# A change to a kernel

A Trainium2 kernel in Tile. Each change is traced through the code before it is run; then its result is given, and at the end why.

## The inputs

From the reference program:

~~~python
kernel_name = 'mk_gnn_preln_d1_gnn_r8_07dfc9'
def setup_inputs(seed: int=0):
    np.random.seed(seed)
    _w = jnp.asarray
    def _rec_inputs():
        import jax
        import jax.numpy as jnp
        _gk = jax.random.key(seed)
        x = -8.776e-05 + 1 * jax.random.normal(jax.random.fold_in(_gk, 1), (2500, 256), jnp.float32)
        src = jax.random.randint(jax.random.fold_in(_gk, 2), (80000,), 0, 2500, jnp.int32)
        dst = jax.random.randint(jax.random.fold_in(_gk, 3), (80000,), 0, 2500, jnp.int32)
        _o = jnp.argsort(dst, stable=True)
        src = src[_o]
        dst = dst[_o]
        return (x, src, dst)
    x, src, dst = _rec_inputs()
    def _L0_gnn_setup():
        import jax, jax.numpy as jnp
        import numpy as np
        N = 2500
        E = 40000
        DIN = 256
        DOUT = 256
        L = 3
        def _edge_conv(x, src, dst, W, b):
            xi = x[dst]
            xj = x[src]
            m = jnp.concatenate([xi, xj - xi], axis=-1) @ W + b
            s = jax.ops.segment_sum(m, dst, num_segments=N)
            cnt = jax.ops.segment_sum(jnp.ones((dst.shape[0],), m.dtype), dst, num_segments=N)
            return s / jnp.maximum(cnt, 1.0)[:, None]
        key = jax.random.key(seed)
        ks = jax.random.split(key, 4 + 2 * L)
        x = jax.random.normal(ks[0], (N, DIN), dtype=jnp.float32)
        edge_index = jax.random.randint(ks[1], (2, E), 0, N, dtype=jnp.int64)
        scale = 0.05
        inp = {'x': x, 'edge_index': edge_index}
        din = DIN
        for l in range(L):
            inp[f'W{l}'] = jax.random.normal(ks[2 + l], (2 * din, DOUT), dtype=jnp.float32) * scale
            inp[f'b{l}'] = jnp.zeros((DOUT,), dtype=jnp.float32)
            din = DOUT
        cat_dim = DIN + L * DOUT
        inp['Wf'] = jax.random.normal(ks[2 + L], (cat_dim, DOUT), dtype=jnp.float32) * scale
        inp['bf'] = jnp.zeros((DOUT,), dtype=jnp.float32)
        return inp
    _L0_gnn_all = _L0_gnn_setup()
    _L0_gnn_in = {k: v for k, v in _L0_gnn_all.items() if k in ('W0', 'b0', 'W1', 'b1', 'W2', 'b2', 'Wf', 'bf')}
    del _L0_gnn_all
    return {'x': x, 'src': src, 'dst': dst, 'L0_gnn_W0': _L0_gnn_in['W0'], 'L0_gnn_b0': _L0_gnn_in['b0'], 'L0_gnn_W1': _L0_gnn_in['W1'], 'L0_gnn_b1': _L0_gnn_in['b1'], 'L0_gnn_W2': _L0_gnn_in['W2'], 'L0_gnn_b2': _L0_gnn_in['b2'], 'L0_gnn_Wf': _L0_gnn_in['Wf'], 'L0_gnn_bf': _L0_gnn_in['bf']}
~~~

## The kernel

This version passes the check below. Parts that the changes do not touch are left out, as marked.

~~~python
from contextlib import ExitStack
import concourse.bass as bass
import concourse.tile as tile
from concourse import mybir
from concourse.masks import make_identity
from concourse._compat import with_exitstack
F32 = mybir.dt.float32
I32 = mybir.dt.int32
AF = mybir.ActivationFunctionType
OP = mybir.AluOpType
PSUM = bass.MemoryType.PSUM
DRAM = bass.MemoryType.DRAM
@with_exitstack
def general(ctx: ExitStack, tc: tile.TileContext, x, src, dst, Ws, bs, Wf, bf, out):
    nc = tc.nc
    P = 128
    N, D = x.shape
    E = src.shape[0]
    NT = (N + P - 1) // P
    NP = NT * P
    LAST = N - (NT - 1) * P
    L = len(Ws)
    DC = D // P
# ... lines 24 to 26 left out
    EB = J * P
    G = 512
    NG = NP // G
    TG = G // P
# ... lines 31 to 33 left out
    assert E == NCH * P and NCH == NB * J and NP % G == 0 and NT % KL == 0 and EB < BIG
    assert CELLS + EB < 2 ** 24
    const = ctx.enter_context(tc.tile_pool(name="const", bufs=1))
    dram = ctx.enter_context(tc.tile_pool(name="dram", bufs=1, space=DRAM))
    ps_big = ctx.enter_context(tc.tile_pool(name="ps_big", bufs=2, space=PSUM))
    ps_one = ctx.enter_context(tc.tile_pool(name="ps_one", bufs=1, space=PSUM))
    ps_mix = ctx.enter_context(tc.tile_pool(name="ps_mix", bufs=2, space=PSUM))
    work = ctx.enter_context(tc.tile_pool(name="work", bufs=2))
    at = dram.tile([CELLS + EB, 1], F32, name="at")
    build = ctx.enter_context(ExitStack())
    bpool = build.enter_context(tc.tile_pool(name="build", bufs=1))
    bwork = build.enter_context(tc.tile_pool(name="bwork", bufs=3))
    src_i = bpool.tile([P, NCH], I32, name="src_i")
    dst_i = bpool.tile([P, NCH], I32, name="dst_i")
# ... lines 48 to 56 left out
    ident = const.tile([P, P], F32, name="ident")
    make_identity(nc, ident)
    ones = const.tile([P, 1], F32, name="ones")
    nc.vector.memset(ones, 1.0)
    acc = const.tile([P, NT, D], F32, name="acc")
    nc.vector.memset(acc[:, NT - 1, :], 0.0)
    xr = x[0:(NT - 1) * P, :].rearrange("(k p) d -> p k d", p=P)
    for a in range(0, NT - 1, KL):
        b = min(a + KL, NT - 1)
        nc.scalar.dma_start(acc[:, a:b, :], xr[:, a:b, :])
    nc.scalar.dma_start(acc[:LAST, NT - 1, :], x[(NT - 1) * P:N, :])
    def row_of(v, name):
        t = const.tile([P, D], F32, name=name)
        nc.scalar.dma_start(t, bass.AP(tensor=v.tensor, offset=v.offset, ap=[[0, P], [1, D]]))
        return t
    wf_sb = const.tile([P, (L + 1) * DC, D], F32, name="wf_sb")
    nc.scalar.dma_start(wf_sb, Wf.rearrange("(c p) d -> p c d", p=P))
    bf_sb = row_of(bf, "bf_sb")
    w_sb, b_sb = [], []
    for l in range(L):
        w = const.tile([P, 2 * DC, D], F32, name=f"w{l}")
        nc.scalar.dma_start(w, Ws[l].rearrange("(c p) d -> p c d", p=P))
        w_sb.append(w)
        b_sb.append(row_of(bs[l], f"b{l}"))
    order = bpool.tile([P, EB], I32, name="order")
    nc.gpsimd.iota(order, pattern=[[1, EB]], base=0, channel_multiplier=-1)
    spare_i = bpool.tile([P, J], I32, name="spare_i")
    nc.gpsimd.iota(spare_i, pattern=[[P, J]], base=CELLS, channel_multiplier=1)
# ... lines 85 to 87 left out
    for j in range(J):
        nc.vector.tensor_scalar(weight[:, j, :], order, float(j * P), BIG, op0=OP.is_lt, op1=OP.mult)
        nc.vector.tensor_scalar(weight[:, j, :], weight[:, j, :], 1.0, None, op0=OP.add)
    key = bpool.tile([P, NCH], F32, name="key")
    nc.vector.scalar_tensor_tensor(key, src_i, float(NP), dst_i, op0=OP.mult, op1=OP.add)
    past = bpool.tile([P, NB, J], F32, name="past")
    for j in range(J):
        nc.vector.tensor_scalar(past[:, :, j], key.rearrange("p (b j) -> p b j", j=J)[:, :, j],
                                spare[:, j:j + 1], None, op0=OP.subtract)
# ... lines 97 to 102 left out
    def count_block(b):
        row = ps_big.tile([P, 2, G], F32, name="big").rearrange("p a n -> p (a n)")
        for j in range(J):
            c = b * J + j
            nc.tensor.transpose(row[:, j * P:(j + 1) * P], key[:, c:c + 1].to_broadcast([P, P]), ident)
        found = bwork.tile([P, J], F32, name="found")
        for j in range(J):
            c = b * J + j
            junk = bwork.tile([P, EB], F32, name="junk", bufs=1)
            nc.vector.scalar_tensor_tensor(junk, row[:, :EB], key[:, c:c + 1], weight[:, j, :],
                                           op0=OP.is_equal, op1=OP.mult, accum_out=found[:, j:j + 1])
        cell = bwork.tile([P, J], F32, name="cell")
        nc.vector.scalar_tensor_tensor(cell, found, BIG, past[:, b, :], op0=OP.is_lt, op1=OP.mult)
        cell_i = bwork.tile([P, J], I32, name="cell_i")
        nc.vector.tensor_add(cell_i, cell, spare)
        adds = []
        for j in range(J):
            d = nc.gpsimd.indirect_dma_start(
                out=at[:, :], out_offset=bass.IndirectOffsetOnAxis(ap=cell_i[:, j:j + 1], axis=0),
                in_=found[:, j:j + 1], in_offset=None, compute_op=OP.add)
# ... lines 123 to 125 left out
            adds.append(d)
        latest[:] = adds
    h = [const.tile([P, NT, D], F32, name=f"h{i}") for i in range(2)]
    hT = const.tile([P, DC, NP], F32, name="hT")
    def take(l, t):
        ht = h[l % 2][:, t, :]
        pt = ps_one.tile([P, DC, P], F32, name="pt")
        for c in range(DC):
            nc.tensor.transpose(pt[:, c, :], ht[:, c * P:(c + 1) * P], ident)
        nc.scalar.copy(hT[:, :, t * P:(t + 1) * P], pt)
        pf = ps_one.tile([P, D], F32, name="pf")
        for c in range(DC):
            nc.tensor.matmul(pf, hT[:, c, t * P:(t + 1) * P], wf_sb[:, l * DC + c, :],
                             start=(c == 0), stop=(c == DC - 1))
        nc.vector.tensor_add(acc[:, t, :], acc[:, t, :], pf)
        if l == L:
            n = P if t < NT - 1 else LAST
            nc.scalar.dma_start(out[t * P:t * P + n, :], acc[:n, t, :])
    def normalize(t):
        stats = work.tile([P, 6], F32, name="stats")
        nc.vector.bn_stats(stats, acc[:, t, :])
        mv = work.tile([P, 2], F32, name="mv")
        nc.vector.bn_aggr(mv, stats)
        rs = work.tile([P, 1], F32, name="rs")
        nc.vector.tensor_scalar(rs, mv[:, 1:2], 1e-5, None, op0=OP.add)
        nc.scalar.activation(rs, rs, AF.Sqrt)
        nc.vector.reciprocal(rs, rs)
        n = work.tile([P, D], F32, name="n")
        nc.vector.tensor_scalar(n, acc[:, t, :], mv[:, 0:1], rs, op0=OP.subtract, op1=OP.mult)
        nc.scalar.activation(h[0][:, t, :], n, AF.Relu)
        nc.vector.tensor_add(acc[:, t, :], acc[:, t, :], bf_sb)
    wd = [const.tile([P, DC, D], F32, name=f"wd{l}") for l in range(L)]
    for b in range(NB):
        count_block(b)
        if b == 0:
            for l in range(L):
                nc.vector.tensor_sub(wd[l], w_sb[l][:, :DC, :], w_sb[l][:, DC:, :])
        if b < NT:
            normalize(b)
            take(0, b)
    build.close()
    counts = at[0:CELLS, :].rearrange("(k p n) o -> p k (n o)", p=P, n=NP)
    stream = ctx.enter_context(tc.tile_pool(name="stream", bufs=4))
    some = const.tile([P, NT], F32, name="some")
    share = const.tile([P, NT], F32, name="share")
    def group(l, g):
        hl, hn = h[l % 2], h[(l + 1) % 2]
        pa = ps_big.tile([P, 2, G], F32, name="big")
        if l == 0:
            total = work.tile([P, G], F32, name="total")
        for q in range(0, NT, KL):
            a = stream.tile([P, KL, G], F32, name="a")
            behind(nc.sync.dma_start(a, counts[:, q:q + KL, g * G:(g + 1) * G]))
            for k in range(q, q + KL):
                for c in range(DC):
                    nc.tensor.matmul(pa[:, c, :], hl[:, k, c * P:(c + 1) * P], a[:, k - q, :],
                                     start=(k == 0), stop=(k == NT - 1))
                if l == 0:
                    if k == 0:
                        nc.vector.tensor_copy(total, a[:, 0, :])
                    else:
                        nc.vector.tensor_add(total, total, a[:, k - q, :])
        agg = work.tile([P, DC, G], F32, name="agg")
        nc.vector.tensor_copy(agg[:, 0, :], pa[:, 0, :])
        nc.scalar.copy(agg[:, 1, :], pa[:, 1, :])
        if l == 0:
            pc = ps_one.tile([P, D], F32, name="pf")
            for s in range(TG):
                nc.tensor.matmul(pc[:, s:s + 1], total[:, s * P:(s + 1) * P], ones, start=True, stop=True)
            ts = slice(g * TG, (g + 1) * TG)
            nc.vector.tensor_scalar(some[:, ts], pc[:, :TG], 1.0, None, op0=OP.min)
            nc.vector.tensor_scalar(share[:, ts], pc[:, :TG], 1.0, None, op0=OP.max)
            nc.vector.reciprocal(share[:, ts], share[:, ts])
        for s in range(TG):
            t = g * TG + s
            pm = ps_mix.tile([P, 2, D], F32, name="pm")
            for c in range(DC):
                nc.tensor.matmul(pm[:, 0, :], hT[:, c, t * P:(t + 1) * P], wd[l][:, c, :],
                                 start=(c == 0), stop=(c == DC - 1))
            for c in range(DC):
                nc.tensor.matmul(pm[:, 1, :], agg[:, c, s * P:(s + 1) * P], w_sb[l][:, DC + c, :],
                                 start=(c == 0), stop=(c == DC - 1))
            m = work.tile([P, D], F32, name="m")
            nc.vector.tensor_add(m, pm[:, 0, :], b_sb[l])
            nc.vector.scalar_tensor_tensor(m, pm[:, 1, :], share[:, t:t + 1], m, op0=OP.mult, op1=OP.add)
            nc.scalar.activation(hn[:, t, :], m, AF.Relu, scale=some[:, t:t + 1])
            take(l + 1, t)
    for l in range(L):
        for g in range(NG):
# ... lines 215 to 220 stand in the diff
        pass
def weave(one, n_one, two, n_two):
    i = j = 0
    while one is not None or two is not None:
        if two is None or (one is not None and i * n_two <= j * n_one):
            if next(one, DONE) is DONE:
                one = None
            i += 1
        else:
            if next(two, DONE) is DONE:
                two = None
            j += 1
def chain(*its):
    for it in its:
        yield from it
@with_exitstack
# ... lines 237 to 242 stand in the diff
    NT = (N + P - 1) // P
    NP = NT * P
    LAST = N - (NT - 1) * P
    L = len(Ws)
    DC = D // P
    R = E // P
    W = 6
    CH = 2
    S = 8
    CAP = CH * P
    NW = (N + W - 1) // W
    NV = NW * W
# ... lines 255 to 263 stand in the diff
    assert E == P * R and NV <= NP and BW * NB <= 512 and G <= 512 and CAP <= 256
    assert E + P < 2 ** 24 and NV - (NT - 1) * P <= PAD < P and D == DC * P
    const = ctx.enter_context(tc.tile_pool(name="const", bufs=1))
    dram = ctx.enter_context(tc.tile_pool(name="wdram", bufs=1, space=DRAM))
    ps_agg = ctx.enter_context(tc.tile_pool(name="ps_agg", bufs=2, space=PSUM))
    ps = ctx.enter_context(tc.tile_pool(name="ps", bufs=4, space=PSUM))
    wpool = ctx.enter_context(tc.tile_pool(name="wpool", bufs=2))
    hot = ctx.enter_context(tc.tile_pool(name="hot", bufs=2))
    def bank():
        return ps.tile([P, 512], F32, name="bank")
    def two_banks():
        return ps_agg.tile([P, DC, 512], F32, name="pa")
    acc = const.tile([P, NT, D], F32, name="acc")
    hT = const.tile([P, DC, NP], F32, name="hT")
    zh = const.tile([P, NT, D], F32R, name="zh")
    zl = const.tile([P, NT, D], F32R, name="zl")
    key_m = const.tile([P, NW, CH, 4], BF16, name="key_m")
    key_n = const.tile([P, NW, CH, 4], BF16, name="key_n")
    away = const.tile([P, WG, CAP], BF16, name="away")
    cnt = const.tile([P, NV], BF16, name="cnt")
    share = const.tile([P, NT], F32, name="share")
    brow = const.tile([P, L, D], F32, name="brow")
    bf_sb = const.tile([P, D], F32, name="bf_sb")
    ident = const.tile([P, P], F32, name="ident")
    ones = const.tile([P, 1], F32, name="ones")
# ... lines 289 to 300 stand in the diff
    SP.dma_start(first_i, dst.rearrange("(p c) -> p c", p=P)[:, 0:1])
    DVE.memset(acc[:, NT - 1, :], 0.0)
    xr = x[0:(NT - 1) * P, :].rearrange("(k p) d -> p k d", p=P)
    def load_x(queue, a, b):
# ... lines 305 to 327 stand in the diff
    lim_i = pp.tile([P, WG], I32, name="lim_i")
    POOL.iota(lim_i, pattern=[[P * W, WG]], base=0, channel_multiplier=W)
# ... lines 330 to 342 stand in the diff
    blk = pp.tile([P, WG], F32, name="blk")
    blk_i = pp.tile([P, WG], I32, name="blk_i")
    base = pp.tile([P, WG], F32, name="base")
    start_f = pp.tile([P, WG], F32, name="start_f")
    start_i = pp.tile([P, WG], I32, name="start_i")
    first = pp.tile([P, 1], F32, name="first")
    dst_rows = dst.rearrange("(p c) -> p c", p=P)
    src_e = src.rearrange("(e o) -> e o", o=1)
    dst_e = dst.rearrange("(e o) -> e o", o=1)
# ... lines 352 to 399 stand in the diff
        pt = bank()
        for q, k in enumerate((km, kn)):
            for j in range(CH):
                PE.transpose(pt[:, q * CAP + j * P:q * CAP + (j + 1) * P], k[:, j * P:(j + 1) * P], ident)
        for q, to in enumerate((key_m, key_n)):
            ACT.copy(to[:, i * P:i * P + n, :, :].rearrange("p n j r -> p j n r"),
                     pt[:, q * CAP:(q + 1) * CAP].rearrange("p (j n) -> p j n", j=CH)[:, :, :n]
# ... lines 407 to 419 stand in the diff
        part = deg_dram[i * PW:min((i + 1) * PW, NV)]
        ACT.dma_start(cnt[:, i * PW:min((i + 1) * PW, NV)],
                     bass.AP(tensor=part.tensor, offset=part.offset, ap=[[0, P], [1, min(PW, NV - i * PW)]]))
        yield
    def shares():
        cnt_n = hot.tile([P, NT], BF16, name="cnt_n")
        ACT.dma_start(cnt_n, deg_dram[0:NP].rearrange("(t p) -> p t", p=P))
        found = hot.tile([P, 1], F32, name="found")
        DVE.reduce_sum(found, deg.rearrange("p i c -> p (i c)"), axis=mybir.AxisListType.X)
        pf = bank()
        PE.matmul(pf[0:1, 0:1], found, ones, start=True, stop=True)
        DVE.tensor_scalar(missing, pf[0:1, 0:1], float(E), None, op0=OP.not_equal)
        yield
        some = hot.tile([P, NT], F32, name="some")
        DVE.tensor_scalar(share, cnt_n, 1.0, None, op0=OP.max)
        DVE.reciprocal(share, share)
        DVE.tensor_scalar(some, cnt_n, 1.0, None, op0=OP.min)
        DVE.tensor_mul(share, share, some)
        yield
    mv = pp.tile([P, NT, 2], F32, name="mv")
    rs = pp.tile([P, NT], F32, name="rs")
    off = pp.tile([P, NT], F32, name="off")
    def stats(b):
# ... lines 443 to 463 stand in the diff
                 pt[:, :, :D].rearrange("p i (c n) -> p i c n", c=DC))
    def nodes_split(l, t):
        pz = bank()
        for c in range(DC):
            PE.matmul(pz[:, :D], hT[:, c, t * P:(t + 1) * P], ws[l][1][:, c, :],
                      start=(c == 0), stop=(c == DC - 1))
        sc = share[:, t:t + 1]
        if t == NT - 1:
            zf = hot.tile([P, D], F32, name="zf")
            if l:
                DVE.scalar_tensor_tensor(zf, pz[:, :D], sc, brow[:, l, :], op0=OP.mult, op1=OP.add)
            else:
                DVE.tensor_add(zf, pz[:, :D], brow[:, l, :])
            ACT.copy(zh[:, t, :], zf)
            DVE.tensor_sub(zl[:, t, :], zf, zh[:, t, :].bitcast(F32))
        elif l:
# ... lines 480 to 508 stand in the diff
            one_m = hot.tile([P, BW * CH, P], BF16, name="one_m")
            one_n = hot.tile([P, BW * CH, NB], BF16, name="one_n")
            k = nb * CH
            for one, iota, keys_, m in ((one_m, iota_m, key_m, P), (one_n, iota_n, key_n, NB)):
                DVE.tensor_tensor(
                    one[:, :k, :].rearrange("p k (m r) -> p k m r", r=4),
                    iota.rearrange("p (m r) -> p m r", r=4).unsqueeze(1).to_broadcast([P, k, m // 4, 4]),
                    keys_[:, ws_, :, :].rearrange("p w j r -> p (w j) r").unsqueeze(2).to_broadcast([P, k, m // 4, 4]),
                    op=OP.is_equal)
            pb = bank()
            for w in range(nb):
                for j in range(CH):
                    PE.matmul(pb[:, w * NB:(w + 1) * NB], one_m[:, w * CH + j, :], one_n[:, w * CH + j, :],
                              start=(j == 0), stop=(j == CH - 1))
            ACT.copy(
# ... lines 524 to 529 stand in the diff
    def load_a(g):
        a = new_a(g)
        n = group_of(g)[1]
        SP.dma_start(a[:, :, :n].bitcast(F32), a_dram[g][:, :, :n])
        return a
# ... lines 535 to 555 stand in the diff
    stats(0)
    next(find)
    scales(0)
# ... lines 559 to 642 stand in the diff
                del tiles[g]
                tiles[groups[j + 2]] = load_a(groups[j + 2])
    for t in range(NT):
        final(L, t)
def gnn_kernel(tc: tile.TileContext, x, src, dst, Ws, bs, Wf, bf, out):
    nc = tc.nc
    with tc.tile_pool(name="flag", bufs=1) as flag:
        missing = flag.tile([1, 1], I32, name="missing")
        by_windows(tc, x, src, dst, Ws, bs, Wf, bf, out, missing)
        again = nc.values_load(missing, min_val=0, max_val=1)
        with tc.If(again > 0):
            general(tc, x, src, dst, Ws, bs, Wf, bf, out)
_LAYERS = 3
_INS = ["x", "src", "dst"] + [f"L0_gnn_{n}{l}" for l in range(_LAYERS) for n in "Wb"] + ["L0_gnn_Wf", "L0_gnn_bf"]
def kernel(**inputs):
    import numpy as _np
    import concourse.bacc as _bacc
    import concourse.tile as _tile
    from concourse import mybir as _mybir
    from concourse.bass_utils import run_bass_kernel_spmd as _run
    nc = _bacc.Bacc("TRN2", target_bir_lowering=False, num_devices=1)
    arrays, aps = {}, {}
    for name in _INS:
        a = _np.ascontiguousarray(inputs[name])
        arrays[f"in_{name}_dram"] = a
        aps[name] = nc.dram_tensor(f"in_{name}_dram", a.shape, _mybir.dt.from_np(a.dtype), kind="ExternalInput").ap()
    shape = tuple(inputs["x"].shape)
    out = nc.dram_tensor("out_0_dram", shape, _mybir.dt.float32, kind="ExternalOutput").ap()
    with _tile.TileContext(nc) as tc:
        gnn_kernel(tc, aps["x"], aps["src"], aps["dst"],
                   [aps[f"L0_gnn_W{l}"] for l in range(_LAYERS)], [aps[f"L0_gnn_b{l}"] for l in range(_LAYERS)],
                   aps["L0_gnn_Wf"], aps["L0_gnn_bf"], out)
    r = _run(nc, [arrays], core_ids=[0])
    return r.results[0]["out_0_dram"]
~~~

## The check

Each version is built for the chip and then run in the instruction-level simulator with its race detector on. The run must end, and the outputs must be finite and agree with the reference within bounds. A version can fail by a data race, a semaphore race, a deadlock, NaN or inf, wrong values, a read of memory that it has not written, or a refusal by the build. The simulator fills memory that was never written with NaN and refuses most reads of bytes that still belong to an earlier tile. Tile gives a tile its slot at its first write; tiles of one tag take their slots in the order in which the code first writes them, while other ready work may be reordered; a deadlock over slots is found when the kernel is built.

## Change 1, to the kernel above

~~~diff
--- before.py
+++ after.py
@@ -215,6 +215,14 @@
             group(l, g)
 F32R = mybir.dt.float32r
 BF16 = mybir.dt.bfloat16
+class InOrder:
+    def __init__(self, tc, engine):
+        self.tc, self.engine = tc, engine
+    def __getattr__(self, name):
+        call = getattr(self.engine, name)
+        def ordered(*args, **kwargs):
+            return self.tc.keep_in_program_order(call(*args, **kwargs))
+        return ordered
 DONE = object()
 def run(it):
     for _ in it:
@@ -237,6 +245,7 @@
 def by_windows(ctx: ExitStack, tc: tile.TileContext, x, src, dst, Ws, bs, Wf, bf, out, missing):
     nc = tc.nc
     PE, DVE, ACT, POOL, SP = nc.tensor, nc.vector, nc.scalar, nc.gpsimd, nc.sync
+    DVEo = InOrder(tc, DVE)
     P = 128
     N, D = x.shape
     E = src.shape[0]
@@ -255,9 +264,11 @@
     WG = (NW + P - 1) // P
     NB = NT * W
     BW = 4
-    GW = 84
-    G = GW * W
-    NG = (NV + G - 1) // G
+    GWS = [42]
+    while sum(GWS) < NW:
+        GWS.append(min(84, NW - sum(GWS)))
+    G = max(GWS) * W
+    NG = len(GWS)
     FAR = 1024.0
     PAD = 96
     assert NP * FAR < 2 ** 24 and W <= S and NT * S <= 256
@@ -289,12 +300,15 @@
     iota_m = const.tile([P, P], BF16, name="iota_m")
     iota_n = const.tile([P, NB], BF16, name="iota_n")
     deg = const.tile([P, WG, W], F32, name="deg")
+    gsum = const.tile([P, WG, W + 2], F32, name="gsum")
+    nc_ = const.tile([P, W + 2], F32, name="nc_")
     deg_b = const.tile([P, WG, W], BF16, name="deg_b")
     lim = const.tile([P, WG], F32, name="lim")
     a_dram = [dram.tile([P, NT, G], F32, name=f"a_dram{g}") for g in range(NG)]
     deg_dram = dram.tile([WG * P * W], BF16, name="deg_dram")
-    apools = [ctx.enter_context(tc.tile_pool(name="apool0", bufs=1))]
+    apools = [None, ctx.enter_context(tc.tile_pool(name="apool1", bufs=1))]
     pre = ctx.enter_context(ExitStack())
+    apool_s = pre.enter_context(tc.tile_pool(name="apool_s", bufs=1))
     pp = pre.enter_context(tc.tile_pool(name="pre", bufs=1))
     pw = pre.enter_context(tc.tile_pool(name="prework", bufs=2))
     first_i = pp.tile([P, 1], I32, name="first_i")
@@ -305,23 +319,24 @@
         queue.dma_start(acc[:, a:min(b, NT - 1), :], xr[:, a:min(b, NT - 1), :])
         if b == NT:
             queue.dma_start(acc[:LAST, NT - 1, :], x[(NT - 1) * P:N, :])
-    batches = [(0, 2), (2, 6), (6, 12), (12, NT)]
-    load_x(ACT, *batches[0])
-    load_x(SP, *batches[1])
-    load_x(ACT, *batches[2])
+    batches = [(0, 2), (2, 6), (6, 8), (8, 14), (14, NT)]
+    chunks = [(0, 2), (2, 6), (6, 12), (12, NT)]
+    load_x(ACT, *chunks[0])
+    load_x(SP, *chunks[1])
+    load_x(ACT, *chunks[2])
     ws = [None] * L
     wfs = [None] * (L + 1)
-    def load_w(l):
-        wt = wpool.tile([P, DC, D], F32, name="wt")
-        wb = wpool.tile([P, DC, D], F32, name="wb")
-        SP.dma_start(wb, Ws[l][D:2 * D, :].rearrange("(c p) d -> p c d", p=P))
-        SP.dma_start(wt, Ws[l][0:D, :].rearrange("(c p) d -> p c d", p=P))
-        ws[l] = wt, wb
+    def load_wb(l):
+        ws[l] = wpool.tile([P, DC, D], F32, name="wt"), wpool.tile([P, DC, D], F32, name="wb")
+        SP.dma_start(ws[l][1], Ws[l][D:2 * D, :].rearrange("(c p) d -> p c d", p=P))
+    def load_wt(l):
+        SP.dma_start(ws[l][0], Ws[l][0:D, :].rearrange("(c p) d -> p c d", p=P))
     def load_wf(l):
         wfs[l] = wpool.tile([P, DC, D], F32, name="wf")
         SP.dma_start(wfs[l], Wf[l * D:(l + 1) * D, :].rearrange("(c p) d -> p c d", p=P))
-    load_w(0)
-    load_x(SP, *batches[3])
+    load_wb(0)
+    load_x(SP, *chunks[3])
+    load_wt(0)
     load_wf(0)
     SP.dma_start(bf_sb, bass.AP(tensor=bf.tensor, offset=bf.offset, ap=[[0, P], [1, D]]))
     make_identity(nc, ident)
@@ -330,13 +345,17 @@
     im_i = pp.tile([P, NT * S], I32, name="im_i")
     POOL.iota(im_i, pattern=[[1, NT * S]], base=0, channel_multiplier=0)
     POOL.memset(brow, 0.0)
-    POOL.memset(deg, 0.0)
+    nc_i = pp.tile([P, W + 2], I32, name="nc_i")
+    POOL.iota(nc_i, pattern=[[-1, W + 2]], base=1, channel_multiplier=0)
     for l in range(L):
         SP.dma_start(brow[PAD:PAD + 1, l, :], bs[l].rearrange("(o d) -> o d", o=1))
-    load_w(1)
-    load_wf(1)
+    for l in (1,):
+        load_wb(l)
+        load_wt(l)
+        load_wf(l)
     DVE.memset(ones, 1.0)
-    DVE.tensor_copy(lim, lim_i)
+    DVEo.tensor_copy(lim, lim_i)
+    DVEo.tensor_copy(nc_, nc_i)
     warm = pp.tile([P, 1], F32, name="warm")
     ACT.activation(warm, ones, AF.Sqrt)
     below = pp.tile([P, WG], F32, name="below")
@@ -352,48 +371,52 @@
     rows, edges = [None] * WG, [None] * WG
     def search_rows():
         row = bank()
-        DVE.tensor_copy(first, first_i)
+        DVEo.tensor_copy(first, first_i)
         PE.matmul(row[:, :P], first.to_broadcast([P, P]), ident, start=True, stop=True)
         yield
         for i in range(WG):
             junk = pw.tile([P, P], BF16, name="junk0")
-            DVE.tensor_scalar(junk, row[:, :P], lim[:, i:i + 1], None, op0=OP.is_lt, op1=OP.add,
+            DVEo.tensor_scalar(junk, row[:, :P], lim[:, i:i + 1], None, op0=OP.is_lt, op1=OP.add,
                               accum_out=below[:, i:i + 1])
-        DVE.tensor_scalar(blk, below, -1.0, 0.0, op0=OP.add, op1=OP.max)
-        DVE.tensor_copy(blk_i, blk)
-        for i in range(WG):
-            rows[i] = pp.tile([P, R], I32, name=f"rows{i}")
-            POOL.indirect_dma_start(
-                out=rows[i], out_offset=None, in_=dst_rows,
-                in_offset=bass.IndirectOffsetOnAxis(ap=blk_i[:, i:i + 1], axis=0))
-        yield
-    def search(i):
-        junk = pw.tile([P, R], BF16, name="junk1")
+        DVEo.tensor_scalar(blk, below, -1.0, 0.0, op0=OP.add, op1=OP.max)
+        DVEo.tensor_copy(blk_i, blk)
+        for i in range(2):
+            get_rows(i)
+        yield
+    def get_rows(i):
+        rows[i] = pw.tile([P, R], I32, name="rows")
+        POOL.indirect_dma_start(
+            out=rows[i], out_offset=None, in_=dst_rows,
+            in_offset=bass.IndirectOffsetOnAxis(ap=blk_i[:, i:i + 1], axis=0))
+    def search(i, DVE=DVE):
+        junk = pp.tile([P, R], BF16, name="junk1")
         DVE.tensor_scalar(junk, rows[i], lim[:, i:i + 1], None, op0=OP.is_lt, op1=OP.add,
                           accum_out=base[:, i:i + 1])
         DVE.scalar_tensor_tensor(start_f[:, i:i + 1], blk[:, i:i + 1], float(R), base[:, i:i + 1],
                                  op0=OP.mult, op1=OP.add)
         DVE.tensor_scalar(start_i[:, i:i + 1], start_f[:, i:i + 1], float(E - CAP), None, op0=OP.min)
-        es = pp.tile([P, CAP], I32, name=f"es{i}")
-        ed = pp.tile([P, CAP], I32, name=f"ed{i}")
+        es = pw.tile([P, CAP], I32, name="es")
+        ed = pw.tile([P, CAP], I32, name="ed")
         for t, of in ((ed, dst_e), (es, src_e)):
             POOL.indirect_dma_start(
                 out=t, out_offset=None, in_=of,
                 in_offset=bass.IndirectOffsetOnAxis(ap=start_i[:, i:i + 1], axis=0))
         edges[i] = es, ed
+        if i + 2 < WG:
+            get_rows(i + 2)
     def keys(i):
         n = min(P, NW - i * P)
         es, ed = edges[i]
         DVE.tensor_scalar(away[:, i, :], ed, lim[:, i:i + 1], None, op0=OP.subtract)
-        lo_i = pw.tile([P, CAP], I32, name="lo_i")
+        lo_i = pp.tile([P, CAP], I32, name="lo_i")
         DVE.tensor_scalar(lo_i, es, P - 1, None, op0=OP.bitwise_and)
-        km = pw.tile([P, CAP], F32, name="km")
+        km = pp.tile([P, CAP], F32, name="km")
         ACT.copy(km, lo_i)
-        hi_i = pw.tile([P, CAP], I32, name="hi_i")
+        hi_i = pp.tile([P, CAP], I32, name="hi_i")
         DVE.tensor_scalar(hi_i, es, ~(P - 1), 4, op0=OP.bitwise_and, op1=OP.logical_shift_right)
-        near = pw.tile([P, CAP], F32, name="near")
+        near = pp.tile([P, CAP], F32, name="near")
         DVE.tensor_scalar(near, away[:, i, :], 0.0, float(W - 1), op0=OP.max, op1=OP.min)
-        kn = pw.tile([P, CAP], F32, name="kn")
+        kn = pp.tile([P, CAP], F32, name="kn")
         DVE.scalar_tensor_tensor(kn, near, FAR, hi_i, op0=OP.mult, op1=OP.add)
         DVE.scalar_tensor_tensor(kn, away[:, i, :], 1.0 - FAR, kn, op0=OP.mult, op1=OP.add)
         yield
@@ -407,13 +430,13 @@
                      .unsqueeze(3).to_broadcast([P, CH, n, 4]))
         yield
     def degrees(i):
-        n = min(P, NW - i * P)
-        for c in range(W):
+        for q in range(W + 2):
             junk = hot.tile([P, CAP], BF16, name="junk2")
-            DVE.tensor_scalar(junk[:n], away[:n, i, :], float(c), None, op0=OP.is_equal, op1=OP.add,
-                              accum_out=deg[:n, i, c:c + 1])
-            if c % 2:
+            ACT.activation(junk, away[:, i, :], AF.Relu, bias=nc_[:, q:q + 1], accum_out=gsum[:, i, q:q + 1])
+            if q % 2:
                 yield
+        DVE.scalar_tensor_tensor(deg[:, i, :], gsum[:, i, 1:W + 1], -2.0, gsum[:, i, 0:W], op0=OP.mult, op1=OP.add)
+        DVE.tensor_add(deg[:, i, :], deg[:, i, :], gsum[:, i, 2:W + 2])
         DVE.tensor_copy(deg_b[:, i, :], deg[:, i, :])
         PW = P * W
         ACT.dma_start(deg_dram[i * PW:(i + 1) * PW].rearrange("(p c) -> p c", c=W), deg_b[:, i, :])
@@ -443,21 +466,20 @@
         t0, t1 = batches[b]
         for t in range(t0, t1):
             st = pw.tile([P, 6], F32, name="st")
-            DVE.bn_stats(st, acc[:, t, :])
-            DVE.bn_aggr(mv[:, t, :], st)
-        DVE.tensor_scalar(rs[:, t0:t1], mv[:, t0:t1, 1], 1e-5, None, op0=OP.add)
+            DVEo.bn_stats(st, acc[:, t, :])
+            DVEo.bn_aggr(mv[:, t, :], st)
+        DVEo.tensor_scalar(rs[:, t0:t1], mv[:, t0:t1, 1], 1e-5, None, op0=OP.add)
         ACT.activation(rs[:, t0:t1], rs[:, t0:t1], AF.Sqrt)
     def scales(b):
         t0, t1 = batches[b]
-        DVE.reciprocal(rs[:, t0:t1], rs[:, t0:t1])
-        DVE.scalar_tensor_tensor(off[:, t0:t1], mv[:, t0:t1, 0], -1.0, rs[:, t0:t1], op0=OP.mult, op1=OP.mult)
+        DVEo.reciprocal(rs[:, t0:t1], rs[:, t0:t1])
+        DVEo.scalar_tensor_tensor(off[:, t0:t1], mv[:, t0:t1, 0], -1.0, rs[:, t0:t1], op0=OP.mult, op1=OP.mult)
     def turn(q):
         pt = two_banks()
         for i in range(2):
             t = 2 * q + i
             h0 = pw.tile([P, D], F32, name="h0")
             ACT.activation(h0, acc[:, t, :], AF.Relu, bias=off[:, t:t + 1], scale=rs[:, t:t + 1])
-            POOL.tensor_add(acc[:, t, :], acc[:, t, :], bf_sb)
             for c in range(DC):
                 PE.transpose(pt[:, i, c * P:(c + 1) * P], h0[:, c * P:(c + 1) * P], ident)
         ACT.copy(hT[:, :, 2 * q * P:(2 * q + 2) * P].rearrange("p c (i n) -> p i c n", i=2),
@@ -480,29 +502,41 @@
             ACT.activation(zh[:, t, :], pz[:, :D], AF.Copy, scale=sc)
             DVE.scalar_tensor_tensor(zl[:, t, :], pz[:, :D], sc, zh[:, t, :].bitcast(F32),
                                      op0=OP.mult, op1=OP.subtract)
-        else:
-            ACT.copy(zh[:, t, :], pz[:, :D])
-            DVE.tensor_sub(zl[:, t, :], pz[:, :D], zh[:, t, :].bitcast(F32))
+    def first_split(t, n):
+        pz = bank()
+        for i in range(n):
+            for c in range(DC):
+                PE.matmul(pz[:, i * D:(i + 1) * D], hT[:, c, (t + i) * P:(t + i + 1) * P], ws[0][1][:, c, :],
+                          start=(c == 0), stop=(c == DC - 1))
+        ACT.copy(zh[:, t:t + n, :], pz[:, :n * D].rearrange("p (i d) -> p i d", i=n))
+        DVE.tensor_sub(zl[:, t:t + n, :], pz[:, :n * D].rearrange("p (i d) -> p i d", i=n),
+                       zh[:, t:t + n, :].bitcast(F32))
+    def first_final(t, n):
+        po = bank()
+        for i in range(n):
+            for c in range(DC):
+                PE.matmul(po[:, i * D:(i + 1) * D], hT[:, c, (t + i) * P:(t + i + 1) * P], wfs[0][:, c, :],
+                          start=(c == 0), stop=(c == DC - 1))
+        DVE.tensor_add(acc[:, t:t + n, :], acc[:, t:t + n, :], po[:, :n * D].rearrange("p (i d) -> p i d", i=n))
     def final(l, t):
         po = bank()
         for c in range(DC):
             PE.matmul(po[:, :D], hT[:, c, t * P:(t + 1) * P], wfs[l][:, c, :],
                       start=(c == 0), stop=(c == DC - 1))
-        if l:
-            DVE.scalar_tensor_tensor(acc[:, t, :], po[:, :D], share[:, t:t + 1], acc[:, t, :],
-                                     op0=OP.mult, op1=OP.add)
-        else:
-            DVE.tensor_add(acc[:, t, :], acc[:, t, :], po[:, :D])
+        DVE.scalar_tensor_tensor(acc[:, t, :], po[:, :D], share[:, t:t + 1], acc[:, t, :], op0=OP.mult, op1=OP.add)
         if l == L:
             n = P if t < NT - 1 else LAST
             SP.dma_start(out[t * P:t * P + n, :], acc[:n, t, :])
     def group_of(g):
-        return g * G, min(G, NV - g * G)
+        return sum(GWS[:g]) * W, GWS[g] * W
+    def touched(g):
+        c0, n = group_of(g)
+        return [t for t in range(NT) if (t + 1) * P > c0 and t * P < c0 + n]
     def new_a(g):
         return apools[g % 2].tile([P, NT, G], F32R, name="a")
     def build(g, a):
         c0, n = group_of(g)
-        w0, nw = g * GW, n // W
+        w0, nw = sum(GWS[:g]), GWS[g]
         for s in range(0, nw, BW):
             nb = min(BW, nw - s)
             ws_ = slice(w0 + s, w0 + s + nb)
@@ -524,6 +558,8 @@
                 a[:, :, s * W:(s + nb) * W].rearrange("p t (w c) -> p t w c", c=W),
                 pb[:, :nb * NB].rearrange("p (w t c) -> p t w c", w=nb, c=W))
             yield
+    def finish(g, a):
+        c0, n = group_of(g)
         POOL.tensor_copy(a[PAD:PAD + 1, NT - 1, :n], cnt[PAD:PAD + 1, c0:c0 + n])
         SP.dma_start(a_dram[g][:, :, :n], a[:, :, :n].bitcast(F32))
         yield
@@ -535,21 +571,23 @@
     def by_count(g):
         c0, n = group_of(g)
         for o in range(DC):
-            POOL.tensor_mul(hT[:, o, c0:c0 + n], hT[:, o, c0:c0 + n], cnt[:, c0:c0 + n])
-    def layer(l, g, a):
+            DVE.tensor_mul(hT[:, o, c0:c0 + n], hT[:, o, c0:c0 + n], cnt[:, c0:c0 + n])
+    def layer(l, g, a, between=()):
         c0, n = group_of(g)
         pa = two_banks()
-        for o in range(DC):
-            for c in range(DC):
-                PE.matmul(pa[:, o, :n], ws[l][0][:, c, o * P:(o + 1) * P], hT[:, c, c0:c0 + n],
-                          start=(c == 0), stop=False)
-            yield
         for k in range(NT):
             for o in range(DC):
                 for z in (zh, zl):
                     PE.matmul(pa[:, o, :n], z[:, k, o * P:(o + 1) * P], a[:, k, :n],
-                              start=False, stop=(k == NT - 1 and z is zl))
+                              start=(k == 0 and z is zh), stop=False)
             yield
+            if k == NT // 2:
+                yield from between
+        for o in range(DC):
+            for c in range(DC):
+                PE.matmul(pa[:, o, :n], ws[l][0][:, c, o * P:(o + 1) * P], hT[:, c, c0:c0 + n],
+                          start=False, stop=(c == DC - 1))
+        yield
         ACT.activation(hT[:, :, c0:c0 + n], pa[:, :, :n], AF.Relu)
     find = search_rows()
     next(find)
@@ -559,84 +597,95 @@
     stats(1)
     turn(0)
     scales(1)
-    search(0)
+    stats(2)
+    search(0, DVEo)
+    turn(1)
+    scales(2)
+    stats(3)
+    turn(2)
+    scales(3)
     DVE.tensor_copy(iota_m, im_i[:, :P])
     DVE.tensor_copy(iota_n.rearrange("p (t c) -> p t c", c=W), im_i.rearrange("p (t c) -> p t c", c=S)[:, :, :W])
-    DVE.tensor_sub(ws[0][0], ws[0][0], ws[0][1])
-    turn(1)
-    nodes_split(0, 0)
-    nodes_split(0, 1)
-    stats(2)
-    turn(2)
-    nodes_split(0, 2)
-    nodes_split(0, 3)
-    scales(2)
-    for i in range(1, WG):
-        search(i)
+    first_split(0, 2)
     turn(3)
-    nodes_split(0, 4)
-    nodes_split(0, 5)
-    keys0 = keys(0)
-    next(keys0)
-    stats(3)
+    first_split(2, 2)
+    run(keys(0))
+    stats(4)
+    scales(4)
     turn(4)
-    nodes_split(0, 6)
-    next(keys0)
-    scales(3)
-    nodes_split(0, 7)
+    first_split(4, 2)
     def rest_of_nodes():
         for q in range(5, NT // 2):
             turn(q)
             yield
-            for t in (2 * q - 2, 2 * q - 1):
-                nodes_split(0, t)
-                yield
-        for t in (NT - 2, NT - 1):
-            nodes_split(0, t)
+            first_split(2 * q - 4, 2)
             yield
-        for t in range(NT):
-            final(0, t)
+        first_split(NT - 4, 2)
+        yield
+        first_split(NT - 2, 1)
+        nodes_split(0, NT - 1)
+        yield
+    a = apool_s.tile([P, NT, GWS[0] * W], F32R, name="a_s")
+    weave(build(0, a), 11, rest_of_nodes(), 12)
+    DVE.tensor_sub(ws[0][0], ws[0][0], ws[0][1])
+    finished = set()
+    def outputs_and_counts(g):
+        ts = [t for t in touched(g) if t not in finished]
+        finished.update(ts)
+        while ts:
+            n = min(2, len(ts))
+            first_final(ts[0], n)
+            ts = ts[n:]
             yield
-    a = new_a(0)
-    weave(chain(degrees(0), keys(1), keys(2), keys(3), build(0, a)), 34, rest_of_nodes(), 37)
-    pre.close()
-    apools.append(ctx.enter_context(tc.tile_pool(name="apool1", bufs=1)))
-    by_count(0)
-    later = chain(*[degrees(i) for i in range(1, WG)], shares())
+        by_count(g)
+        yield
+    def more_edges():
+        for i in range(1, WG):
+            search(i)
+            yield
+            yield from keys(i)
+        yield from degrees(1)
+    held = None
     for g in range(NG):
+        between = outputs_and_counts(g)
         if g + 1 < NG:
+            if g == 1:
+                pre.close()
+                apools[0] = ctx.enter_context(tc.tile_pool(name="apool0", bufs=1))
             a1 = new_a(g + 1)
+            one = build(g + 1, a1)
             if g == 0:
-                DVE.tensor_sub(ws[1][0], ws[1][0], ws[1][1])
-                weave(chain(later, build(1, a1)), 33, layer(0, 0, a), 22)
+                weave(chain(degrees(0), finish(0, a), one, finish(1, a1)), 28, layer(0, g, a, between), 26)
+                run(more_edges())
+            elif g == 1:
+                weave(chain(degrees(2), degrees(3), shares(), one, finish(2, a1)), 33, layer(0, g, a, between), 26)
             else:
-                weave(build(g + 1, a1), 22, layer(0, g, a), 22)
-            by_count(g + 1)
-            held = a
-            a = a1
+                weave(chain(one, finish(g + 1, a1)), 22, layer(0, g, a, between), 26)
+            held, a = a, a1
         else:
-            run(layer(0, g, a))
+            run(layer(0, g, a, between))
+    DVE.tensor_sub(ws[1][0], ws[1][0], ws[1][1])
     tiles = {NG - 1: a, NG - 2: held}
     for l in range(1, L):
         groups = list(range(NG))
         if l % 2:
             groups.reverse()
         if l + 1 < L:
-            load_w(l + 1)
+            load_wb(l + 1)
+            load_wt(l + 1)
             DVE.tensor_sub(ws[l + 1][0], ws[l + 1][0], ws[l + 1][1])
         load_wf(l + 1)
-        g1 = groups[0]
-        c0, n = group_of(g1)
-        touched = [t for t in range(NT) if (t + 1) * P > c0 and t * P < c0 + n]
-        order = [t for t in range(NT) if t not in touched] + touched
-        for t in order:
+        last = touched(groups[0])
+        for t in [t for t in range(NT) if t not in last] + last:
             nodes_split(l, t)
-        done = set()
+        if l == 1:
+            for t in range(NT):
+                POOL.tensor_add(acc[:, t, :], acc[:, t, :], bf_sb)
+        finished.clear()
         for j, g in enumerate(groups):
-            c0, n = group_of(g)
-            for t in range(NT):
-                if (t + 1) * P > c0 and t * P < c0 + n and t not in done:
-                    done.add(t)
+            for t in touched(g):
+                if t not in finished:
+                    finished.add(t)
                     final(l, t)
             run(layer(l, g, tiles[g]))
             if j + 2 < NG:
~~~

### Trace

**Step 1. Hunks in order.**
- `InOrder`/`DVEo`: a wrapper that passes some DVE instructions to `tc.keep_in_program_order`.
- `GWS`: group widths become a list, which changes `NG`, `group_of` and the `a_dram` count.
- Const tiles `gsum` and `nc_` are new. `apool1` is now allocated first, `apool_s` sits inside `pre`, and `apool0` comes later.
- `batches` is separated from `chunks`. `load_w` is split into `load_wb`/`load_wt`. `memset(deg)` is removed and `nc_i` added.
- `rows`, `es`, `ed` move to `pw` (two slots). `junk1` and the key scratch tiles move to `pp` (one slot).
- `degrees` uses ACT Relu sums.
- `turn` loses the `bf_sb` add, which moves to `l == 1`.
- `first_split`/`first_final` handle two tiles per PSUM bank.
- `finish` is cut out of `build`. `by_count` moves to DVE. `layer` puts the hT term last and takes `between`.
- The main sequence is rewritten.

**Step 2. Group sizes.** NT = 20, NW = 417, NV = 2502, WG = 4. `GWS` = [42, 84, 84, 84, 84, 39], which sums to 417, so NG = 6 and G = 504. Group starts in columns are 0, 252, 756, 1260, 1764, 2268, and the last has n = 234, ending at 2502. `a_s` is [128, 20, 252], exactly group 0's n. One PSUM bank holds 512 fp32, so 504 fits.

**Step 3. Space.** Does the SBUF still fit? Const tiles, rounded to 32 bytes:
- `acc`, `hT`, `zh`, `zl`: 81920
- `key_m`, `key_n`: 13344
- `away` 2048, `cnt` 5024, `share` 96, `brow` 3072, `bf_sb` 1024, `ident` 512, `ones` 32, the iotas 512
- `deg` 96, `gsum` 128, `nc_` 32, `deg_b` 64, `lim` 32

These total 107936. `wpool` takes 12288, `hot` 11392 and `flag` 32, giving 131648. Two apools of 40320 make 212288. The Trainium skill's SBUF page gives about 208 KiB usable, which is roughly 212992, so by that figure about 704 bytes remain.

During `pre`, 131648 + 40320 = 171968 is taken. `apool_s` is 20160, `pp` about 7744 (`junk1` 1280, five key tiles 5120, `im_i` 640, small ones) and `pw` 11776 (`rows` 5056, `es` and `ed` 4096, `junk0` 512, `h0` 2048, `st` 64). Together they are 39680, below the 40320 that `apool0` occupies later. It fits in both phases. PSUM stays at 2×2 + 4 = 8 banks.

**Step 4. Pool lifetime.** Does anything use `pre` after `pre.close()` at g = 1? `a_s` is last read by `layer(0, 0, a)` and by `finish(0, a)`'s DMA, both emitted at g = 0. `run(more_edges())` (`search`, `keys`, `degrees(1)`) also ends at g = 0. At g = 1, `degrees(2)`, `degrees(3)` and `shares()` use `away`, `nc_`, `gsum`, `deg`, all const, and `hot`. `held` is `a_s` for one trip, but at the end `held` is group 4 and `a` group 5. Closed.

**Step 5. Slots.** Does program order ever need a slot still held?
- `rows`: `get_rows(0)` and `(1)` fill both. `search(0)` reads `rows[0]` before `get_rows(2)`, and `search(1)` reads `rows[1]` before `get_rows(3)`.
- `es`/`ed`: the third allocation is in `search(2)`, after `run(keys(0))` read the first.
- `a`: odd groups use `apool1`. Group 3 is built at g = 2, after `layer(0, 1)`. Group 4 reuses group 2's slot at g = 3, after `layer(0, 2)`.
- `pa`: the layer holds one of two, and nothing woven with it takes `two_banks()`, since every turn comes earlier.

Program order is therefore feasible, and pinning DVE instructions to it closes no cycle.

**Step 6. Statistics and turns.** `turn(q)` needs tiles 2q and 2q+1. Turn 0 uses batch (0,2). Turns 1 and 2 use (2,6) after `scales(1)`. Turn 3 uses (6,8) after `scales(2)`. Turns 4 to 6 use (8,14) after `scales(3)`. Turns 7 to 9 use (14,20) after `scales(4)`. `first_split` covers 0, 2, 4, then 2q−4 = 6, 8, 10, 12, 14, then 16 and 18. `nodes_split(0, NT - 1)` does 19 with its bias row. All 20 tiles are written before `layer(0, 0)`.

**Step 7. Keys before builds.** Groups 0 and 1 use windows 0 to 125, all in block 0, which `run(keys(0))` provides. Group 2 uses 126 to 209 and needs block 1; `more_edges` ran before it. Later groups have all blocks.

**Step 8. Degrees.** `nc_[q]` = 1−q for q = 0..7. Column c is S[c] − 2S[c+1] + S[c+2], where S sums relu(away+1−q). For integers this is 1 exactly when away = c. Slices 1:7, 0:6 and 2:8 fit W+2 = 8.

Without the memset, are rows past window 416 sane? There `lim` ≥ 2502 and dst ≤ 2499, so away+1 ≤ −2 and every sum is 0. `deg` is written on all partitions for all four blocks before `shares`. Relevant `away` values are small integers, exact in bf16, and the sums are exact in fp32. `gsum` is an output accumulator with no earlier memset; each q writes its own column.

**Step 9. `cnt` before its readers in the weave.** `degrees(0)` emits its `cnt` DMA on its fifth step, and `finish(0, a)` is the sixth. The test `i * 26 <= j * 28` alternates about one to one. `between` starts after the layer's eleventh step, so both are emitted earlier, and k = 19 reads `a[PAD]` later still. `degrees(0)` covers columns 0 to 767, enough for groups 0 and 1. Group 2 needs up to 1259, and `degrees(1)` covers to 1535. Group 3's `finish` and the rest come after `degrees(2)` and `degrees(3)`.

**Step 10. hT order.** Can `by_count` or the layer's Relu spoil a tile before `first_final`? `touched` gives 0–1, 2–5, 6–9, 10–13, 14–17 and 18–19 after removing `finished`. A boundary tile such as 1 (columns 128 to 255) is finished at g = 0, before `by_count(0)`. The counted hT is then read by the final matmuls of `layer`, emitted after `between`.

**Step 11. PSUM accumulation.** In `layer`, bank o receives one `start`, at k = 0 with `zh`, and all later matmuls accumulate. In `first_split`, the second half's `start` clears bits over the whole bank. The Trainium skill's PSUM page says only bits are cleared, not data, and the first half is already complete, so its sums stay. The same holds for `first_final`. Each DVE instruction there has one PSUM input.

**Step 12. Bias and weights.** `bf_sb` is added once per tile at `l == 1`, before `final(1, t)`. `ws[0][0]` is subtracted before `layer(0, 0)`, and `ws[1][0]` before layer 1. At l = 1, `load_wf(2)` reuses `wfs[0]`'s slot after the last `first_final`. Reloads at j+2 keep parity, and l = 2 starts with groups 0 and 1 resident.

**Step 13. Weighing.** No fault was found. The definition of `keep_in_program_order` is not printed. The riskiest new access is `by_count(0)` and `a[PAD]` reading `cnt` inside the weave; it is closed by `degrees(0)` standing first in the chain. Next is the SBUF margin of about 704 bytes, which the sum closes. The forecast is that the version passes.

Verdict before the run: it passes the check (chance of passing: 86 in 100).

### Result

The version passed the check.

## Why change 1 passed

A near version read memory that it had not written, or went out of bounds:

~~~text
RuntimeError: Attempt to read data for sbuf tensor cnt_83 (id: 14) accessed memory that's uninitialized
~~~

From that version to this one:

~~~diff
--- before.py
+++ after.py
@@ -559,4 +559,6 @@
                 pb[:, :nb * NB].rearrange("p (w t c) -> p t w c", w=nb, c=W))
             yield
+    def finish(g, a):
+        c0, n = group_of(g)
         POOL.tensor_copy(a[PAD:PAD + 1, NT - 1, :n], cnt[PAD:PAD + 1, c0:c0 + n])
         SP.dma_start(a_dram[g][:, :, :n], a[:, :, :n].bitcast(F32))
@@ -654,10 +656,10 @@
             one = build(g + 1, a1)
             if g == 0:
-                weave(chain(degrees(0), one), 27, chain(layer(0, g, a, between)), 26)
+                weave(chain(degrees(0), finish(0, a), one, finish(1, a1)), 28, layer(0, g, a, between), 26)
                 run(more_edges())
             elif g == 1:
-                weave(chain(degrees(2), degrees(3), shares(), one), 33, layer(0, g, a, between), 26)
+                weave(chain(degrees(2), degrees(3), shares(), one, finish(2, a1)), 33, layer(0, g, a, between), 26)
             else:
-                weave(one, 22, layer(0, g, a, between), 26)
+                weave(chain(one, finish(g + 1, a1)), 22, layer(0, g, a, between), 26)
             held, a = a, a1
         else:
~~~

The risk is `cnt`. `weave(build(0, a), 11, rest_of_nodes(), 12)` is written before `degrees(0)`, the first writer of `cnt`. In the near version `build` itself ended with `POOL.tensor_copy(a[PAD:PAD + 1, NT - 1, :n], cnt[PAD:PAD + 1, c0:c0 + n])`, so the copy for group 0 stood ahead of every write to `cnt`. Tile derives its waits from accesses in program order, so a read written first has no producer to wait for. The message names `cnt_83` as uninitialised; that copy is the reader, since the near version's other reads of `cnt` come after the writes to their columns.

The change moves the copy and the store into `finish` and writes `chain(degrees(0), finish(0, a), one, finish(1, a1))`. `degrees(0)` takes five steps and writes columns 0 to 767; `finish(0, a)` is the sixth and reads 0 to 251. `layer(0, 0, a)` reaches k = 19 on its 22nd step, and the weave runs about one to one, so the bias row of `a` is filled before the matmul that reads it. `by_count(0)` comes on the layer's 13th step, also later. Groups 1 and 2 need columns up to 755 and 1259; `degrees(0)` and `degrees(1)` cover 767 and 1535.

The trace in hindsight. The forecast was right. Step 9 decided it: it puts the `cnt` write ahead of `finish(0, a)`. One step is false. Step 3, "rounded to 32 bytes", gives "`key_m`, `key_n`: 13344", but each holds 6672 bytes, which rounds to 6688, so the pair takes 13376. The constants come to 107968, the two-apool total to 212320, and "704 bytes remain" should be about 500, counted from about 212,800 usable; its 131648 and 171968 are 32 short as well, and the 704 recurs in step 13. The conclusion stands. The pass settles that the build found room and that `keep_in_program_order`, whose definition is not printed, closed no cycle here. Chip behaviour was not run.

To carry over. When a builder is moved ahead of the code that fills a buffer, check whether its last lines read that buffer. If they do, those lines must be written after the first write of those columns and before their own consumer.
